# A change to a kernel

A Trainium2 kernel in raw Bass. Each change is traced through the code before it is run; then its result is given, and at the end why.

## The inputs

The reference program's inputs, by name, type and shape:

~~~text
x: float32 [2, 512, 1024]
ctx_4096: float32 [2, 1024, 1024]
L0_attn_Wqkv: float32 [1024, 768]
L0_attn_bqkv: float32 [768]
L0_attn_Wo: float32 [256, 1024]
L0_attn_bo: float32 [1024]
L0_xattn_x1_scale: float32 [1]
L0_xattn_x1_zp: float32 [1]
L0_xattn_x2_scale: float32 [1]
L0_xattn_x2_zp: float32 [1]
L0_ffn_c1_w: float32 [16, 1024]
L0_ffn_c2_w: float32 [3584, 16]
L0_ffn_w1: float32 [3584, 1024]
L0_ffn_w2t: float32 [3584, 1024]
~~~

## The kernel

This version passes the check below. Parts that the changes do not touch are left out, as marked.

~~~python
from contextlib import ExitStack
import concourse.bass as bass
from concourse import mybir
P = 128
F32 = mybir.dt.float32
F32R = mybir.dt.float32r
BF16 = mybir.dt.bfloat16
ALU = mybir.AluOpType
ACT = mybir.ActivationFunctionType
AX = mybir.AxisListType
KB = 1024
BANK = 512
U1_BANK = 4
RING = 6
EPS = 1e-5
WARM = 44
FLOOR = -2.0 ** 120
ROUND = 12582912.0
QMAX = 255.0
# ... lines 20 to 28 stand in the diff
    jobs += [("PT", 1, i) for i in range(4)]
    jobs += both("WO", 0) + both("WO", 1) + both("O", 1)
    for t in range(2, 6):
        jobs += both("WO", t)
    jobs += both("CB", 0) + both("WO", 6) + both("XA", 0) + both("WO", 7) + both("XA", 1) + both("CB", 1)
    for t in range(2, 7):
        jobs += both("XA", t)
    jobs += both("T3", 0) + both("T3", 1) + both("XA", 7)
    for t in range(2, 6):
        jobs += both("T3", t)
    jobs += [("U", 0)] + both("T3", 6) + both("T3", 7)
    return jobs
# ... lines 41 to 53 left out
HI_KINDS = ("T1", "Q", "V", "PT", "O", "T3")
def nth(*job):
    return JOBS.index(job)
def last_in(b):
    return max(n for n in range(NJ) if n % RING == b)
def nth_hi(*job):
# ... lines 60 to 66 stand in the diff
    TB = NT // NB
    KD = D // P
    HD = wqkv.shape[3]
    DC = HD // P
    RANK = c1.shape[2]
    SLOTS = P // RANK
    BLK = 64
    NG = c2.shape[0]
    GH = c2.shape[2]
    GJ = GH // P
    SB = TB * P
    SCALE = 1.0 / 16.0
    assert (D, NT, HD, GH, SB, HD ** 0.5) == (1024, 8, 256, BANK // 2, BANK, 1 / SCALE)
    base = (nc.sbuf_base + 31) // 32 * 32
    def at(name, kb, shape, dt):
        t = nc.alloc_sbuf_tensor_at(name, shape, dt, offset=base + int(kb * KB))
        size = 2 if dt == BF16 else 4
        for d in shape[1:]:
            size *= d
        assert base + int(kb * KB) + size <= nc.sbuf_usable_end, name
        return t
# ... lines 88 to 93 stand in the diff
    q_hi, q_lo, k_hi, k_lo, v_hi, v_lo = (
        [at(f"{n}{b}", 144 + 24 * b + 4 * i, [P, TB, HD] if n[0] == "v" else [P, DC, SB], F32R) for b in range(NB)]
        for i, n in enumerate(("q_hi", "q_lo", "k_hi", "k_lo", "v_hi", "v_lo")))
    xn = at("xn", 192, [P, 2, D], F32)
    ctx_raw = at("ctx_raw", 48, [P, 2, D], F32)
    ctx_slot = [ctx_raw[:, 0, :], ctx_raw[:, 1, :], xn[:, 0, :], xn[:, 1, :]]
    probs = at("probs", 56, [P, TB, SB], F32)
    q2 = [at("q2_0", 32, [P, KD, D], BF16), at("q2_1", 96, [P, KD, D], BF16)]
    pT_hi = at("pT_hi", 64, [P, TB, SB], F32R)
    pT_lo = at("pT_lo", 72, [P, TB, SB], F32R)
    oT_hi = [at(f"oT_hi{b}", kb, [P, DC, SB], F32R) for b, kb in enumerate((80, 56))]
    oT_lo = [at(f"oT_lo{b}", kb, [P, DC, SB], F32R) for b, kb in enumerate((84, 60))]
# ... lines 106 to 117 left out
    H = KD // 2
# ... lines 119 to 139 left out
    bo_b = at("bo_b", 200, [P, D], F32)
# ... lines 141 to 149 left out
    id_f = small("id_f", [P, P], F32)
# ... lines 151 to 159 left out
    rstd = small("rstd", [P, NT], F32)
    nmr = small("nmr", [P, NT], F32)
# ... lines 162 to 176 left out
    with ExitStack() as ctx:
# ... lines 178 to 181 left out
        row_sum = {rnd: score_bank[0][:, (4 + rnd) * NT:(5 + rnd) * NT] for rnd in (1, 2)}
        u_bank = [bank[nth("U", 0) % RING], bank[U1_BANK]]
        c1_wide = c1_raw[:, :, :].rearrange("p k (o r) -> p k o r", o=1)
        q1T_bank = bank[7][:, :].bitcast(BF16)
        def sem(name):
# ... lines 187 to 192 stand in the diff
        Wo_loaded = sem("Wo_loaded")
        c1_loaded = sem("c1_loaded")
        c2_loaded = sem("c2_loaded")
        r_loaded = [sem(f"r_loaded{i}") for i in range(4)]
        w2_loaded = [sem(f"w2_loaded{j}") for j in range(2)]
# ... lines 198 to 203 left out
        mm_done = sem("mm_done")
        hi_done = sem("hi_done")
        bank_free = sem("bank_free")
        vec = sem("vec")
        mv_done = sem("mv_done")
        mean_ready = sem("mean_ready")
        var_done = sem("var_done")
        normed3 = sem("normed3")
        eps_ready = sem("eps_ready")
        root_table = sem("root_table")
# ... lines 214 to 219 stand in the diff
        W_lo_done = sem("W_lo_done")
        bo_added = sem("bo_added")
        nbias_ready = sem("nbias_ready")
        exp_done = sem("exp_done")
        Wo_hi_done = sem("Wo_hi_done")
# ... lines 225 to 261 left out
        unit_done = sem("unit_done")
        unit_added = sem("unit_added")
        def job_bank(*job):
            return bank[nth(*job) % RING]
        def job_pair(kind, a):
# ... lines 267 to 272 stand in the diff
            return t if rnd == 1 else TB + t
        def value_halves(b, i):
            first, second = (bank[7], job_bank("V", b, i)) if (b, i) == (0, 0) else 2 * (job_bank("V", b, i),)
            return first[:, 0:HD], second[:, HD:2 * HD]
        NU = 2 * NT
# ... lines 278 to 312 left out
        def _(sp):
            def load_x(*tiles):
                for t in tiles:
                    sp.dma_start(x[:, t, :], x_in[t]).then_inc(x_loaded[t], 16)
            def load_W(i, *halves):
                for h in halves:
                    k = slice(h * KD // 2, (h + 1) * KD // 2)
                    sp.dma_start(W_raw[:, i, k, :], wqkv[i][:, k, :]).then_inc(W_loaded[i][h], 16)
            load_x(0, 1)
            load_W(W_ORDER[0], 0, 1)
            load_x(2, 3)
            load_W(W_ORDER[1], 0, 1)
            for dst, src in ((bqk_s[:, :], bqk), (bv_b[:, :], bv.partition_broadcast(P)),
                             (bo_b[:, :], bo.partition_broadcast(P))):
                sp.dma_start(dst, src).then_inc(bias_loaded, 16)
# ... lines 328 to 336 stand in the diff
                sp.dma_start(ctx_slot[i % 4], ctx_in[i]).then_inc(ctx_loaded[i % 4], 16)
            def load_r(g, i):
                r, a = divmod(i, 2)
                sp.dma_start(raws[i][:, :, :].rearrange("p k m -> p (k m)"),
                             w1[g * GJ + r][:, a * BANK:(a + 1) * BANK]).then_inc(r_loaded[i], 16)
            def load_w2(g, j):
                sp.dma_start(w2_raw[:, j, :], w2[g * GJ + j]).then_inc(w2_loaded[j], 16)
            def load_c2(g):
                for i in range(SLOTS):
                    sp.dma_start(c2_raw[RANK * i:RANK * (i + 1), :], c2[g]).then_inc(c2_loaded, 16)
            sp.wait_ge(mm_done, nth("V", 1, 1) + 1)
            sp.dma_start(c1_raw[:, :, :], c1).then_inc(c1_loaded, 16)
            sp.wait_ge(mm_done, nth("O", 1, 1) + 1)
# ... lines 350 to 353 left out
            sp.wait_ge(mm_done, nth("CB", 1, 1) + 1)
            load_c2(0)
            sp.wait_ge(c2_done, 1)
            load_c2(1)
            def next_group(g, last):
                sp.wait_ge(hid_done, g * 4 + 4)
                for i in (2, 3, 0, 1):
                    load_r(g + 1, i)
                if not last:
                    sp.wait_ge(c2_done, g + 2)
                    load_c2(g + 2)
                sp.wait_ge(unit_done, g * NU + NU)
# ... lines 366 to 370 left out
            for p in range(1, NU - 2, 2):
                t = tile_order(NG - 1)[p // 2]
                sp.wait_ge(unit_added, (NG - 1) * NU + p + 1)
                sp.dma_start(out[t], x[:, t, :]).then_inc(stored, 16)
            t = tile_order(NG - 1)[NT - 1]
            for n in range(2):
                c = slice(n * BANK, (n + 1) * BANK)
                sp.wait_ge(unit_added, (NG - 1) * NU + NU - 1 + n)
                sp.dma_start(out[t][:, c], x[:, t, c]).then_inc(stored, 16)
            sp.wait_ge(stored, 16 * (NT + 1))
        @block.gpsimd
        def _(pool):
            nc.gpsimd.memset(id_f[:, :], 0.0).then_inc(ident_zeroed, 1)
            pool.wait_ge(ident_zeroed, 1)
            nc.gpsimd.affine_select(out=id_f[:, :], in_=id_f[:, :], compare_op=ALU.not_equal, fill=1.0,
                                    base=0, pattern=[[-1, P]], channel_multiplier=1).then_inc(ident_ready, 1)
            for n, i in enumerate(W_ORDER):
                for h in range(2):
                    if (n, h) == (0, 0):
                        pool.wait_ge(V_hi_done, 1)
                    else:
                        pool.wait_ge(W_hi_done, 2 * n + h)
                    k = slice(h * KD // 2, (h + 1) * KD // 2)
# ... lines 394 to 402 stand in the diff
                        pool.wait_ge(bo_added, NT)
                    pool.wait_ge(q2_done, KD * (b + 1))
                else:
                    pool.wait_ge(summing, b * (KD - 2) + i - 1)
                add = q2_sum[b][:, :].bitcast(F32) if i > 1 else q2[b][:, 0, :]
                nc.gpsimd.tensor_tensor(q2_sum[b][:, :], add, q2[b][:, i, :],
                                        ALU.add).then_inc(q2_summed if i == KD - 1 else summing, 1)
            def cut_Wo():
                pool.wait_ge(Wo_hi_done, 1)
                nc.gpsimd.tensor_tensor(Wo_lo[:, :, :], Wo_raw[:, :, :], Wo_hi[:, :, :].bitcast(F32),
                                        ALU.subtract).then_inc(Wo_lo_done, 1)
            for i in range(NB * KD):
                pool.wait_ge(ctx_rounded, i + 1)
                if i == KD:
                    add_q2(0, 1)
                    add_q2(0, 2)
                    pool.wait_ge(mm_done, nth("Q", 1, 3) + 1)
                nc.gpsimd.tensor_scalar(q2[i // KD][:, i % KD, :], ctx_slot[i % 4], -(ROUND + CENTRE), 1.0,
                                        ALU.add, ALU.mult).then_inc(q2_done, 1)
# ... lines 422 to 427 left out
            add_q2(0, 7)
            pool.wait_ge(c1_hi_done, 1)
            odd = c1_cut[:, :, :, :].rearrange("p k (a s) r -> p k a s r", s=2)[:, :, :, 1, :]
            nc.gpsimd.tensor_tensor(odd, c1_wide.to_broadcast([P, KD, SLOTS // 2, RANK]), odd.bitcast(F32),
                                    ALU.subtract).then_inc(c1_done, 1)
# ... lines 433 to 439 stand in the diff
                pool.wait_ge(rstd_ready, nth_chain(2, t) + 1)
                if t >= 4:
                    pool.wait_ge(mm_done, nth("T3", t - 4, 1) + 1)
                nc.gpsimd.tensor_scalar(xn3[t % 4][:, :], x[:, t, :], rstd[:, t:t + 1], nmr[:, t:t + 1], ALU.mult,
                                        ALU.add).then_inc(normed3, 1)
            def lo_A(g, i, raw, hi, lo):
                pool.wait_ge(A_hi_done, cuts_before(g) + (i + 1))
                nc.gpsimd.tensor_tensor(lo[:, :, :], raw[:, :, :], hi[:, :, :].bitcast(F32), ALU.subtract).then_inc(A_lo_done, 1)
            def lo_w2(g, j):
                pool.wait_ge(w2_hi_done, g * GJ + (j + 1))
                nc.gpsimd.tensor_tensor(w2_lo[:, j, :], w2_raw[:, j, :], w2_hi[:, j, :].bitcast(F32), ALU.subtract).then_inc(w2_lo_done, 1)
# ... lines 451 to 473 left out
            def lo_T(n, half):
                pool.wait_ge(T_hi_done, 2 * (1, 2, 4, 3).index(n) + half + 1)
                k = slice(2 * half, 2 * half + 2)
                nc.gpsimd.tensor_tensor(T_lo[n][:, k, :], T_raw[n][:, k, :], T_hi[n][:, k, :].bitcast(F32),
                                        ALU.subtract).then_inc(T_lo_done, 1)
# ... lines 479 to 536 left out
        def _(act):
            def roots(rnd, t):
# ... lines 539 to 542 left out
                else:
                    act.wait_ge(mv_done, s.stop if rnd == 0 else NT + s.stop - TB)
                nc.scalar.activation(sdev[:, s], var[rnd][:, s] if on_act(rnd, t) else mv[:, s, 1], ACT.Sqrt, bias=eps,
                                     scale=4.0).then_inc(sdev_ready, 1)
            def variance(rnd, t):
# ... lines 548 to 551 left out
                nc.scalar.activation(spread[:, n % 2, :], x[:, t, :], ACT.Square, bias=mean32[rnd][:, t:t + 1],
                                     scale=1.0 / 32.0, accum_out=var[rnd][:, t:t + 1]).then_inc(var_done, 1)
            def norm(rnd, t):
                act.wait_ge(rstd_ready, nth_chain(rnd, t) + 1)
                if rnd == 0 and t >= 2:
                    act.wait_ge(mm_done, nth("T1", t - 2, 1) + 1)
                if rnd == 1 and t < 2:
                    act.wait_ge(q2_done, 2 * KD - 1 + t)
                if rnd == 1 and t >= 2:
                    act.wait_ge(q1_done, t - 1)
                dst = xn[:, t % 2, :]
                mul, add = (qmul, qadd) if rnd == 1 else (rstd, nmr)
                func = ACT.Relu if rnd == 1 else ACT.Identity
                nc.scalar.activation(dst, x[:, t, :], func, bias=add[:, t:t + 1],
                                     scale=mul[:, t:t + 1]).then_inc(normed, 1)
            def hi_T(rnd, t, h):
                job = ("T1" if rnd == 0 else "T3", t, h)
                act.wait_ge(mm_done, nth(*job) + 1)
# ... lines 570 to 575 stand in the diff
                nc.scalar.activation(W_hi[:, i, k, :], W_raw[:, i, k, :], ACT.Copy).then_inc(W_hi_done, 1)
            def hi_Q(b, c):
                act.wait_ge(mm_done, nth("Q", b, c) + 1)
                if b == 0 and c == 0:
                    act.wait_ge(bias_loaded, 48)
# ... lines 581 to 583 left out
                nc.scalar.activation(dst[:, c % DC, :], job_bank("Q", b, c)[:, :], ACT.Identity,
                                     bias=bqk_s[:, c:c + 1], scale=1.0).then_inc(hi_done, 1)
            def hi_V(b, i):
                act.wait_ge(vbias_added, 2 * b + i + 1)
                if (b, i) == (0, 0):
                    for s, pv in enumerate(value_halves(0, 0)):
                        last = nc.scalar.activation(v_hi[0][:, s, :], pv, ACT.Copy)
                    last.then_inc(hi_done, 1)
                    return
                nc.scalar.activation(v_hi[b][:, 2 * i:2 * i + 2, :],
                                     job_bank("V", b, i)[:, :].rearrange("p (t d) -> p t d", t=2),
                                     ACT.Copy).then_inc(hi_done, 1)
            def exp(b, i):
                n = b * TB + i
                act.wait_ge(nbias_ready, n + 1)
                if b == 0 and i == 0:
                    act.wait_ge(mm_done, nth("V", 0, 1) + 1)
                if b == 1:
                    act.wait_ge(mm_done, nth("PT", 0, i) + 1)
                nc.scalar.activation(probs[:, i, :], job_bank("S", b, i)[:, :], ACT.Exp, bias=nbias[:, n:n + 1],
                                     scale=SCALE, accum_out=psum_row[:, n:n + 1]).then_inc(exp_done, 1)
            def hi_PT(b, i):
                act.wait_ge(mm_done, nth("PT", b, i) + 1)
                nc.scalar.activation(pT_hi[:, :, i * P:(i + 1) * P],
                                     job_bank("PT", b, i)[:, :].rearrange("p (k m) -> p k m", k=TB),
                                     ACT.Copy).then_inc(hi_done, 1)
            def hi_O(b, c):
                act.wait_ge(mm_done, nth("O", b, c) + 1)
                nc.scalar.activation(oT_hi[b][:, c, :], job_bank("O", b, c)[:, :], ACT.Copy).then_inc(hi_done, 1)
            def scale_ctx(i):
                act.wait_ge(ctx_loaded[i % 4], 16 * (i // 4 + 1))
                nc.scalar.activation(ctx_slot[i % 4], ctx_slot[i % 4], ACT.Relu, bias=qp[:, 3:4],
                                     scale=inv2).then_inc(ctx_scaled, 1)
            def copy_q1T(t):
                act.wait_ge(q1T_done, t + 1)
                if t >= 2:
                    act.wait_ge(mm_done, nth("XA", t - 2, 1) + 1)
                nc.scalar.activation(q1T[:, t % 2, :, :], q1T_bank.rearrange("p (k m) -> p k m", k=KD),
                                     ACT.Copy).then_inc(q1T_copied, 1)
# ... lines 623 to 632 left out
            def hi_A(g, i, src, slot):
                nc.scalar.activation(slot[:, :, :], src[:, :, :], ACT.Copy).then_inc(A_hi_done, 1)
            def plain_hi(g, i):
                if i == 0:
                    if g == 0:
                        act.wait_ge(mm_done, nth("O", 1, 1) + 1)
# ... lines 639 to 642 left out
            def hi_w2(g, j):
                act.wait_ge(w2_loaded[j], g * 16 + 16)
                if isinstance(g, int) and g == 0:
                    act.wait_ge(mm_done, nth("XA", NT - 1, 1) + 1)
                nc.scalar.activation(w2_hi[:, j, :], w2_raw[:, j, :], ACT.Copy).then_inc(w2_hi_done, 1)
            def hi_T_sum(n, half):
                act.wait_ge(T_summing, {1: 3, 2: 8, 4: 12, 3: 17}[n] + {1: 3, 2: 2, 4: 2, 3: 3}[n] * half)
                k = slice(2 * half, 2 * half + 2)
                nc.scalar.activation(T_hi[n][:, k, :], T_raw[n][:, k, :], ACT.Copy).then_inc(T_hi_done, 1)
            def copy_p1(g):
                act.wait_ge(prod_done, fast(g, 4, 0))
                nc.scalar.activation(p1, bank[0][:, :], ACT.Copy).then_inc(p1_copied, 1)
            def hi_u(b):
                if b == 0:
                    act.wait_ge(mm_done, nth("U", 0) + 1)
                else:
                    act.wait_ge(u1_done, 1)
                nc.scalar.activation(u_stack[:, b * SB:(b + 1) * SB], u_bank[b][:, :], ACT.Copy).then_inc(u_hi_done, 1)
# ... lines 661 to 667 left out
            def both(f, *a):
                f(*a, 0)
                f(*a, 1)
# ... lines 671 to 674 left out
            norm(0, 0)
            norm(0, 1)
            both(hi_T, 0, 0)
            hi_W(W_ORDER[0], 1)
            both(hi_T, 0, 1)
            roots(0, 2)
            hi_W(W_ORDER[1], 0)
            norm(0, 2)
            norm(0, 3)
            both(hi_T, 0, 2)
            hi_W(W_ORDER[1], 1)
# ... lines 686 to 705 stand in the diff
            for i in range(4):
                scale_ctx(i)
            for c in range(4):
                hi_Q(1, c)
                scale_ctx(2 * c + 4)
                scale_ctx(2 * c + 5)
            hi_V(1, 0)
# ... lines 713 to 715 left out
            hi_V(1, 1)
            act.wait_ge(mm_done, nth("V", 1, 1) + 1)
            act.dma_start(Wo_raw[:, :, :], wo).then_inc(Wo_loaded, 16)
# ... lines 719 to 722 left out
            nc.scalar.activation(Wo_hi[:, :, :], Wo_raw[:, :, :], ACT.Copy).then_inc(Wo_hi_done, 1)
# ... lines 724 to 732 left out
            nc.scalar.activation(c1_cut[:, :, :, :], c1_wide.to_broadcast([P, KD, SLOTS, RANK]),
                                 ACT.Copy).then_inc(c1_hi_done, 1)
# ... lines 735 to 832 left out
        def _(dve):
            chained = [0]
            def link(ins, off=0):
                chained[0] += 1
                ins.then_inc(vec, 1)
                dve.wait_ge(vec, chained[0] + off)
            def free(ins):
                ins.then_inc(bank_free, 1)
            def stats_of(t, kind=None):
                for n in range(2):
                    if kind:
                        dve.wait_ge(bank_free, nth(kind, t, n) + 1)
                    ins = nc.vector.bn_stats(stats[:, t, 6 * n:6 * n + 6], x[:, t, n * BANK:(n + 1) * BANK])
                link(ins)
                nc.vector.bn_aggr(mv[:, t, :], stats[:, t, :]).then_inc(mv_done, 1)
            def mean_of(rnd, kind, t):
                dve.wait_ge(bank_free, nth(kind, t, 1) + 1)
                nc.vector.tensor_scalar(mean32[rnd][:, t:t + 1], row_sum[rnd][:, t:t + 1], -1.0 / (32 * D), None,
                                        ALU.mult).then_inc(mean_ready, 1)
            def norm_scale(rnd, t):
# ... lines 853 to 862 left out
                if rnd == 1:
                    nc.vector.tensor_scalar(qmul[:, s], rstd_ps[:, s], inv1, None, ALU.mult)
                    link(nc.vector.scalar_tensor_tensor(nmr_ps[:, s], mean, minus, rstd_ps[:, s], ALU.mult, ALU.mult))
                    nc.vector.tensor_scalar(qadd[:, s], nmr_ps[:, s], inv1, qp[:, 1:2], ALU.mult,
                                            ALU.add).then_inc(rstd_ready, 1)
                else:
                    nc.vector.reciprocal(rstd[:, s], root[:, s])
                    nc.vector.scalar_tensor_tensor(nmr[:, s], mean, minus, rstd_ps[:, s], ALU.mult,
                                                   ALU.mult).then_inc(rstd_ready, 1)
            def lo_T(rnd, t, halves=(0, 1)):
                for h in halves:
                    job = ("T1" if rnd == 0 else "T3", t, h)
                    dve.wait_ge(hi_done, nth_hi(*job) + 1)
                    k, m = slice(4 * h, 4 * h + 4), slice((t % TB) * P, (t % TB + 1) * P)
# ... lines 877 to 882 stand in the diff
                free(nc.vector.scalar_tensor_tensor(
                    lo[b][:, c % DC, :], job_bank("Q", b, c)[:, :], bqk_s[:, c:c + 1],
                    hi[b][:, c % DC, :].bitcast(F32), ALU.add, ALU.subtract))
            def lo_V(b, i):
                dve.wait_ge(mm_done, nth("V", b, i) + 1)
                if (b, i) == (0, 0):
                    for pv in value_halves(0, 0):
                        last = nc.vector.tensor_tensor(pv, pv, bv_b[:, :], ALU.add)
                    last.then_inc(vbias_added, 1)
                    dve.wait_ge(hi_done, nth_hi("V", 0, 0) + 1)
                    for s, pv in enumerate(value_halves(0, 0)):
                        last = nc.vector.tensor_tensor(v_lo[0][:, s, :], pv, v_hi[0][:, s, :].bitcast(F32), ALU.subtract)
                    free(last)
                    return
                pv = job_bank("V", b, i)[:, :].rearrange("p (t d) -> p t d", t=2)
                nc.vector.tensor_tensor(
                    pv, pv, bv_b[:, :].rearrange("p (o d) -> p o d", o=1).to_broadcast([P, 2, HD]),
                    ALU.add).then_inc(vbias_added, 1)
                dve.wait_ge(hi_done, nth_hi("V", b, i) + 1)
                free(nc.vector.tensor_tensor(v_lo[b][:, 2 * i:2 * i + 2, :], pv,
                                             v_hi[b][:, 2 * i:2 * i + 2, :].bitcast(F32), ALU.subtract))
            def maxima(b):
                for i in range(TB):
                    n = b * TB + i
                    dve.wait_ge(mm_done, nth("S", b, i) + 1)
                    link(nc.vector.reduce_max(smax[:, n:n + 1], job_bank("S", b, i)[:, :], AX.X))
                    nc.vector.tensor_scalar(nbias[:, n:n + 1], smax[:, n:n + 1], -SCALE, None,
                                            ALU.mult).then_inc(nbias_ready, 1)
# ... lines 911 to 925 left out
            def add_WO(t):
                dve.wait_ge(bo_added, t + 1)
                dve.wait_ge(mm_done, nth("WO", t, 1) + 1)
                if on_act(1, t):
                    nc.vector.scalar_tensor_tensor(x[:, t, :], job_pair("WO", t), pinv[:, t:t + 1], x[:, t, :], ALU.mult,
                                                   ALU.add, accum_out=row_sum[1][:, t:t + 1]).then_inc(bank_free, 2)
                    mean_of(1, "WO", t)
                else:
                    nc.vector.scalar_tensor_tensor(x[:, t, :], job_pair("WO", t), pinv[:, t:t + 1], x[:, t, :], ALU.mult,
                                                   ALU.add).then_inc(bank_free, 2)
            def round_ctx(i):
                r = ctx_slot[i % 4]
                dve.wait_ge(ctx_scaled, i + 1)
# ... lines 939 to 945 stand in the diff
                    dve.wait_ge(mm_done, nth("CB", b, n) + 1)
                    free(nc.vector.tensor_scalar(corr[:, b, n * BANK:(n + 1) * BANK], job_bank("CB", b, n)[:, :],
                                                 cs, None, ALU.mult))
            def row_biases():
                dve.wait_ge(q1_done, NT)
                nc.vector.tensor_scalar(rowbias[:, :], q1_sum[:, :], rb_mul, rb_add, ALU.mult,
                                        ALU.add).then_inc(rowbias_ready, 1)
            def add_XA(t):
                dve.wait_ge(corr_added, t + 1)
                dve.wait_ge(mm_done, nth("XA", t, 1) + 1)
                nc.vector.scalar_tensor_tensor(x[:, t, :], job_pair("XA", t), s12, x[:, t, :], ALU.mult, ALU.add,
                                               accum_out=row_sum[2][:, t:t + 1]).then_inc(bank_free, 2)
                mean_of(2, "XA", t)
            def lo_u(b):
                dve.wait_ge(u_hi_done, b + 1)
                for q in (1, 3):
                    quarter = slice(32 * q, 32 * q + 32)
                    lo = u_stack[quarter, b * SB:(b + 1) * SB]
                    ins = nc.vector.tensor_tensor(lo, u_bank[b][quarter, :], lo.bitcast(F32), ALU.subtract)
# ... lines 965 to 968 left out
            def cut_c2(g, off=0):
# ... lines 970 to 972 left out
                nc.vector.tensor_tensor(c2_stack[half, :], c2_raw[half, :], c2_stack[half, :].bitcast(F32),
                                        ALU.subtract).then_inc(c2_done, 1)
# ... lines 975 to 988 left out
            def lo_h(g, r, b):
                dve.wait_ge(h_hi_done, g * 4 + (c_order(g).index((r, b)) + 1))
                s = slice(b * SB, (b + 1) * SB)
                nc.vector.scalar_tensor_tensor(h_lo[:, r, s], bank[c_bank(g, r, b)][:, :], 0.0,
                                               h_hi[:, r, s].bitcast(F32), ALU.max, ALU.subtract).then_inc(h_lo_done, 1)
            def add_sum(dst, src, part):
                return nc.vector.tensor_tensor(dst, bank[src][:, :], part, ALU.add).then_inc(sum_done, 1)
# ... lines 996 to 1021 left out
            def add_unit(g, p):
# ... lines 1023 to 1025 left out
                if isinstance(g, int) and g == 0:
# ... lines 1027 to 1029 left out
                    nc.vector.scalar_tensor_tensor(x[:, t, c], bank[unit_banks(g)[p]][:, :], rowbias[:, t:t + 1],
                                                   x[:, t, c], ALU.add, ALU.add).then_inc(unit_added, 1)
                else:
                    nc.vector.tensor_tensor(x[:, t, c], bank[unit_banks(g)[p]][:, :], x[:, t, c],
                                            ALU.add).then_inc(unit_added, 1)
# ... lines 1035 to 1047 left out
            lo_T(0, 0, (0,))
            first_stats(3)
            lo_T(0, 0, (1,))
            norm_scale(0, 2)
            lo_T(0, 1)
            lo_T(0, 2)
            dve.wait_ge(bias_loaded, 48)
# ... lines 1055 to 1070 stand in the diff
            nc.vector.tensor_tensor(s12, qp[:, 0:1], qp[:, 2:3], ALU.mult)
            nc.vector.tensor_scalar(d1, qp[:, 1:2], -1.0, CENTRE, ALU.mult, ALU.add)
            link(nc.vector.tensor_scalar(d2, qp[:, 3:4], -1.0, CENTRE, ALU.mult, ALU.add))
            nc.vector.tensor_tensor(cs, s12, d1, ALU.mult)
            link(nc.vector.tensor_tensor(rb_mul, s12, d2, ALU.mult))
            nc.vector.scalar_tensor_tensor(rb_add, rb_mul, float(D), d1, ALU.mult, ALU.mult).then_inc(qp_ready, 1)
# ... lines 1077 to 1079 left out
            nc.vector.tensor_copy(id_b[:, :], id_f[:, :]).then_inc(id_b_ready, 1)
# ... lines 1081 to 1092 left out
            nc.vector.tensor_scalar(ones_r[:, :], id_f[:, :], 0.0, 1.0, ALU.mult, ALU.add).then_inc(ones_r_ready, 1)
# ... lines 1094 to 1210 left out
        def _(pe):
            def take_bank(*job):
                n = nth(*job)
                if n >= RING:
                    pe.wait_ge(bank_free, n - RING + 1)
            def made(*job):
                pe.wait_ge(bank_free, nth(*job) + 1)
            def split_mm(dst, pairs, between=lambda n: None, open_ended=False):
                for n, ((ah, al), (bh, bl)) in enumerate(pairs):
# ... lines 1220 to 1222 left out
                    last = nc.tensor.matmul(dst, al, bh, start=False, stop=n == len(pairs) - 1 and not open_ended)
                return last
            def transpose_norm(rnd, t):
                if rnd == 2:
                    pe.wait_ge(normed3, t + 1)
                else:
                    pe.wait_ge(normed, t + 1)
                for h in range(2):
                    job = ("T1" if rnd == 0 else "T3", t, h)
                    take_bank(*job)
                    for k in range(4):
                        c = slice((4 * h + k) * P, (4 * h + k + 1) * P)
# ... lines 1235 to 1240 stand in the diff
                for s in range(2):
                    if s == 0:
                        pe.wait_ge(V_hi_done, 1)
                    else:
                        take_bank("V", 0, 0)
                    pe.wait_ge(hi_done, nth_hi("T1", s, 1) + 1)
                    for k in range(KD):
                        if s == 0 and k == KD // 2:
                            pe.wait_ge(W_hi_done, 1)
                        nc.tensor.matmul(out[s], xT_hi[0][:, k, cols[s]], W_hi[:, 2, k, :], start=k == 0, stop=False)
                for h in range(2):
                    pe.wait_ge(W_lo_done, h + 1)
                    for s in range(2):
                        for k in range(h * KD // 2, (h + 1) * KD // 2):
                            nc.tensor.matmul(out[s], xT_hi[0][:, k, cols[s]], W_lo[:, 2, k, :], start=False, stop=False)
                for s in range(2):
                    made("T1", s, 1)
                    for k in range(KD):
                        last = nc.tensor.matmul(out[s], xT_lo[0][:, k, cols[s]], W_hi[:, 2, k, :], start=False,
                                                stop=k == KD - 1)
                    if s == 0:
                        between()
                last.then_inc(mm_done, 1)
            def project_qk(b, c):
                take_bank("Q", b, c)
                if b == 0:
                    pe.wait_ge(W_lo_done, 2 * W_ORDER.index(c // DC) + 2)
                m = slice((c % DC) * P, (c % DC + 1) * P)
                split_mm(job_bank("Q", b, c)[:, :],
                         [((W_hi[:, c // DC, k, m], W_lo[:, c // DC, k, m]), (xT_hi[b][:, k, :], xT_lo[b][:, k, :]))
                          for k in range(KD)]).then_inc(mm_done, 1)
            def project_v(b, i, halfway=lambda: None):
                take_bank("V", b, i)
                def second_half(n):
                    if n == KD // 2:
                        pe.wait_ge(W_lo_done, 2)
                for s in range(2):
# ... lines 1278 to 1283 left out
                    last = split_mm(job_bank("V", b, i)[:, s * HD:(s + 1) * HD],
                                    [((xT_hi[b][:, k, m], xT_lo[b][:, k, m]), (W_hi[:, 2, k, :], W_lo[:, 2, k, :]))
                                     for k in range(KD)], second_half)
                last.then_inc(mm_done, 1)
            def scores(b, i):
# ... lines 1289 to 1292 left out
                split_mm(job_bank("S", b, i)[:, :],
                         [((q_hi[b][:, c, m], q_lo[b][:, c, m]), (k_hi[b][:, c, :], k_lo[b][:, c, :]))
                          for c in range(DC)]).then_inc(mm_done, 1)
            def transpose_probs(b, i):
                take_bank("PT", b, i)
                pe.wait_ge(exp_done, b * TB + i + 1)
                for k in range(TB):
                    last = nc.tensor.transpose(job_bank("PT", b, i)[:, k * P:(k + 1) * P],
                                               probs[:, i, k * P:(k + 1) * P], id_f[:, :])
                last.then_inc(mm_done, 1)
            def mix_values(b, c):
# ... lines 1304 to 1307 left out
                split_mm(job_bank("O", b, c)[:, :],
                         [((v_hi[b][:, k, m], v_lo[b][:, k, m]), (pT_hi[:, k, :], pT_lo[:, k, :]))
                          for k in range(TB)]).then_inc(mm_done, 1)
            def project_out(t):
# ... lines 1312 to 1316 left out
                for n in range(2):
                    take_bank("WO", t, n)
                    c = slice(n * BANK, (n + 1) * BANK)
                    split_mm(job_bank("WO", t, n)[:, :],
                             [((oT_hi[t // TB][:, d, m], oT_lo[t // TB][:, d, m]), (Wo_hi[:, d, c], Wo_lo[:, d, c]))
                              for d in range(DC)]).then_inc(mm_done, 1)
# ... lines 1323 to 1329 left out
            def transpose_q1(t):
# ... lines 1331 to 1333 left out
                for k in range(KD):
                    last = nc.tensor.transpose(q1T_bank[:, k * P:(k + 1) * P], q1[:, t % 4, k * P:(k + 1) * P],
                                               id_b[:, :])
                last.then_inc(q1T_done, 1)
            def quantised_product(t):
# ... lines 1339 to 1343 left out
                for n in range(2):
                    take_bank("XA", t, n)
                    for k in range(KD):
                        last = nc.tensor.matmul(job_bank("XA", t, n)[:, :], q1T[:, t % 2, k, :],
# ... lines 1348 to 1350 left out
            def rank_projection(b, between=lambda n: None):
# ... lines 1352 to 1358 left out
                for k in range(KD):
                    between(k)
                    for part in (xT_hi, xT_lo):
                        last = nc.tensor.matmul(u_bank[b][:, :], c1_cut[:, k].rearrange("p s r -> p (s r)"),
# ... lines 1363 to 1365 left out
            def score_pair(g, n):
# ... lines 1367 to 1378 left out
                for s in range(2):
                    t = 2 * pair_order(g)[n] + s
                    last = nc.tensor.matmul(score_bank[n % 2][:, s * GH:(s + 1) * GH], u_stack[:, t * P:(t + 1) * P],
                                            c2_stack[:, :], start=True, stop=True)
                last.then_inc(score_done, 1)
            def product(dst, hi, lo, B, first, closed=False, between=lambda n: None):
                B_hi, B_lo = B
                for k in range(H):
# ... lines 1387 to 1389 left out
                    last = nc.tensor.matmul(dst, lo[:, k, :], B_hi[:, k, :], start=False, stop=closed and k == H - 1)
                return last
            def hidden_mask(g, r, b, alone=False):
                pe.wait_ge(pick_ready, g * PAIRS + (pair_order(g).index(2 * b + 1) + 1))
                for i in range(TB):
                    last = nc.tensor.matmul(bank[c_bank(g, r, b)][:, i * P:(i + 1) * P],
# ... lines 1396 to 1457 left out
            def outputs(g, last_group=False):
                for p in range(NU):
# ... lines 1460 to 1466 left out
                    for j in range(GJ):
# ... lines 1468 to 1471 left out
                        last = nc.tensor.matmul(dst, h_lo[:, j, m], w2_hi[:, j, c], start=False, stop=j == GJ - 1)
                    last.then_inc(unit_done, 1)
                    if not last_group and p in (1, 4, 9, 13):
                        score_pair(g + 1, (1, 4, 9, 13).index(p))
            pe.wait_ge(ident_ready, 1)
            for i in range(WARM):
                nc.tensor.transpose(bank[7][:, (i % 4) * P:(i % 4 + 1) * P], id_f[:, :], id_f[:, :])
            transpose_norm(0, 0)
# ... lines 1480 to 1497 stand in the diff
            project_v(1, 1)
            for i in range(TB):
                transpose_probs(0, i)
            for i in range(TB):
# ... lines 1502 to 1562 left out
def kernel(x, ctx_4096, L0_attn_Wqkv, L0_attn_bqkv, L0_attn_Wo, L0_attn_bo, L0_xattn_x1_scale, L0_xattn_x1_zp,
# ... lines 1564 to 1568 left out
    wqkv, bqkv = np.asarray(L0_attn_Wqkv), np.asarray(L0_attn_bqkv)
    B, S, D = x.shape
    HD = D // 4
    nt, kd, ni = B * S // P, D // P, L0_ffn_w1.shape[0] // P
    c1, c2, w1, w2 = (np.asarray(a) for a in (L0_ffn_c1_w, L0_ffn_c2_w, L0_ffn_w1, L0_ffn_w2t))
# ... lines 1574 to 1579 stand in the diff
        "bv": bqkv[2 * HD:],
        "wo": np.asarray(L0_attn_Wo).reshape(HD // P, P, D).transpose(1, 0, 2),
        "bo": np.asarray(L0_attn_bo),
        "s1": np.asarray(L0_xattn_x1_scale), "z1": np.asarray(L0_xattn_x1_zp),
        "s2": np.asarray(L0_xattn_x2_scale), "z2": np.asarray(L0_xattn_x2_zp),
        "c1": c1.T.reshape(kd, P, rank).transpose(1, 0, 2),
        "c2": c2.reshape(-1, BANK // 2, rank).transpose(0, 2, 1),
        "w1": w1.reshape(ni, P, kd, P).transpose(0, 3, 2, 1).reshape(ni, P, D),
        "w2": w2.reshape(ni, P, D),
# ... lines 1589 to 1596 left out
~~~

## The check

Each version is built for the chip and then run in the instruction-level simulator with its race detector on. The run must end, and the outputs must be finite and agree with the reference within bounds. A version can fail by a data race, a semaphore race, a deadlock, NaN or inf, wrong values, a read of memory that it has not written, or a refusal by the build. The simulator fills memory that was never written with NaN and refuses most reads of bytes that still belong to an earlier tile. The race detector takes semaphore waits and drains, with what follows from them, as order. Queue order serves between TensorE's matmuls and transposes, except in the row-tile case below; on another engine it does not order a compute instruction's write after an earlier compute instruction's read, whatever the distance. It also counts as data races, when nothing orders them, two engines on one PSUM bank and 32-partition quadrant, reads included; two matmuls from different row tiles of one tiling mode into one bank and quadrant; and two Pool instructions in which different Q7 cores both read or both write the same 16 partitions, the cores being counted from each operand's start partition. A wait on an engine's compute instruction covers its earlier compute instructions. Most reads of SBUF or PSUM bytes last written under another tensor's name are refused, padding included.

## Change 1, to the kernel above

~~~diff
--- before.py
+++ after.py
@@ -20,9 +20,8 @@
 CENTRE = 128.0
 def job_order():
     both = lambda kind, a: [(kind, a, 0), (kind, a, 1)]
-    jobs = both("T1", 0) + both("T1", 1) + both("T1", 2) + [("V", 0, 0)] + both("T1", 3) + [("V", 0, 1)]
-    jobs += [("Q", 0, 0), ("Q", 0, 1)] + both("T1", 4) + [("Q", 0, 2)] + both("T1", 5)
-    jobs += [("Q", 0, 3)] + both("T1", 6) + both("T1", 7)
+    jobs = both("T1", 0) + both("T1", 1) + both("T1", 2) + [("V", 0, 0)] + both("T1", 3)
+    jobs += [("Q", 0, 0), ("R", 0), ("Q", 0, 1), ("R", 1), ("Q", 0, 2), ("Q", 0, 3), ("V", 0, 1)]
     jobs += [("S", 0, i) for i in range(4)]
     jobs += [("Q", 1, c) for c in range(4)] + both("V", 1)
     jobs += [("PT", 0, i) for i in range(4)] + [("S", 1, i) for i in range(4)] + both("O", 0)
@@ -60,7 +59,7 @@
     return sum(j[0] in HI_KINDS for j in JOBS[:nth(*job)])
 def nth_chain(rnd, t):
     return next(n for n, (r, first, count) in enumerate(CHAINS) if r == rnd and first <= t < first + count)
-def decoder_layer(nc, x_in, ctx_in, wqkv, bqk, bv, wo, bo, s1, z1, s2, z2, c1, c2, w1, w2, out):
+def decoder_layer(nc, x_in, xT_in, ctx_in, wqkv, bqk, bv, wo, bo, s1, z1, s2, z2, c1, c2, w1, w2, out):
     D = x_in.shape[2]
     NT = x_in.shape[0]
     NB = 2
@@ -88,6 +87,7 @@
     x = at("x", 0, [P, NT, D], F32)
     xT_hi = [at(f"xT_hi{b}", 32 + 32 * b, [P, KD, SB], F32R) for b in range(NB)]
     xT_lo = [at(f"xT_lo{b}", 48 + 32 * b, [P, KD, SB], F32R) for b in range(NB)]
+    xT_raw = at("xT_raw", 80, [P, KD, SB], F32)
     W_hi = at("W_hi", 96, [P, 3, KD, HD], F32R)
     W_lo = at("W_lo", 120, [P, 3, KD, HD], F32R)
     W_raw = at("W_raw", 168, [P, 3, KD, HD], F32)
@@ -187,6 +187,7 @@
             return ctx.enter_context(nc.semaphore(name))
         x_loaded = [sem(f"x_loaded{t}") for t in range(NT)]
         W_loaded = [[sem(f"W_loaded{i}_{h}") for h in range(2)] for i in range(3)]
+        xT_loaded = sem("xT_loaded")
         bias_loaded = sem("bias_loaded")
         qp_loaded = sem("qp_loaded")
         ctx_loaded = [sem(f"ctx_loaded{i}") for i in range(4)]
@@ -214,6 +215,9 @@
         sdev_ready = sem("sdev_ready")
         rstd_ready = sem("rstd_ready")
         normed = sem("normed")
+        xT_normed = sem("xT_normed")
+        xT_hi_done = sem("xT_hi_done")
+        xT_lo_done = sem("xT_lo_done")
         vbias_added = sem("vbias_added")
         W_hi_done = sem("W_hi_done")
         V_hi_done = sem("V_hi_done")
@@ -267,6 +271,8 @@
             n = nth(kind, a, 0) % RING
             assert n % 2 == 0 and nth(kind, a, 1) == nth(kind, a, 0) + 1
             return banks[:, n * BANK:(n + 2) * BANK]
+        def token_pair(p, h):
+            return (slice(None), slice(4 * h, 4 * h + 4), slice(2 * p * P, 2 * (p + 1) * P))
         def on_act(rnd, t):
             return rnd == 2 or rnd == 1 and t < TB
         def nth_var(rnd, t):
@@ -328,9 +334,10 @@
             load_x(4, 5)
             load_W(W_ORDER[2], 0, 1)
             load_x(6, 7)
+            sp.dma_start(xT_raw[:, :, :], xT_in).then_inc(xT_loaded, 16)
             for i, src in enumerate((s1, z1, s2, z2)):
                 sp.dma_start(qp[:, i:i + 1], src.partition_broadcast(P)).then_inc(qp_loaded, 16)
-            sp.wait_ge(mm_done, nth("T1", 7, 1) + 1)
+            sp.wait_ge(mm_done, nth("V", 0, 1) + 1)
             for i in range(NB * KD):
                 if i >= 4:
                     sp.wait_ge(q2_done, i - 3)
@@ -394,9 +401,24 @@
                     nc.gpsimd.tensor_tensor(W_lo[:, i, k, :], W_raw[:, i, k, :], W_hi[:, i, k, :].bitcast(F32),
                                             ALU.subtract).then_inc(W_lo_done, 1)
             pool.wait_ge(bias_loaded, 48)
-            for t in range(NT):
-                pool.wait_ge(normed, t + 1)
-                nc.gpsimd.tensor_tensor(x[:, t, :], x[:, t, :], bo_b[:, :], ALU.add).then_inc(bo_added, 1)
+            def add_bo(*tiles):
+                for t in tiles:
+                    if t < TB:
+                        pool.wait_ge(normed, t + 1)
+                    else:
+                        pool.wait_ge(mv_done, t + 1)
+                    nc.gpsimd.tensor_tensor(x[:, t, :], x[:, t, :], bo_b[:, :], ALU.add).then_inc(bo_added, 1)
+            def lo_xT(p):
+                for h in range(2):
+                    pool.wait_ge(xT_hi_done, 2 * p + h + 1)
+                    at_pair = token_pair(p, h)
+                    nc.gpsimd.tensor_tensor(xT_lo[1][at_pair], xT_raw[at_pair], xT_hi[1][at_pair].bitcast(F32),
+                                            ALU.subtract).then_inc(xT_lo_done, 1)
+            add_bo(0, 1, 2, 3)
+            lo_xT(0)
+            add_bo(4)
+            lo_xT(1)
+            add_bo(5, 6, 7)
             def add_q2(b, i):
                 if i == 1:
                     if b == 0:
@@ -433,7 +455,7 @@
             for i in range(1, KD):
                 add_q2(1, i)
             def add_corr(t):
-                pool.wait_ge(normed, NT + t + 1)
+                pool.wait_ge(normed, TB + t + 1)
                 pool.wait_ge(bank_free, nth("CB", t // TB, 1) + 1)
                 nc.gpsimd.tensor_tensor(x[:, t, :], x[:, t, :], corr[:, t // TB, :], ALU.add).then_inc(corr_added, 1)
             def norm3(t):
@@ -570,6 +592,14 @@
                 nc.scalar.activation(
                     xT_hi[t // TB][:, 4 * h:4 * h + 4, (t % TB) * P:(t % TB + 1) * P],
                     job_bank(*job)[:, :].rearrange("p (k m) -> p k m", k=4), ACT.Copy).then_inc(hi_done, 1)
+            def hi_xT(p):
+                for h in range(2):
+                    if h == 0:
+                        act.wait_ge(xT_normed, p + 1)
+                    else:
+                        act.wait_ge(bank_free, nth("R", p) + 1)
+                    at_pair = token_pair(p, h)
+                    nc.scalar.activation(xT_hi[1][at_pair], xT_raw[at_pair], ACT.Copy).then_inc(xT_hi_done, 1)
             def hi_W(i, h):
                 act.wait_ge(W_loaded[i][h], 16)
                 k = slice(h * KD // 2, (h + 1) * KD // 2)
@@ -686,20 +716,14 @@
             hi_V(0, 0)
             both(hi_T, 0, 3)
             both(hi_W, W_ORDER[2])
-            hi_V(0, 1)
             roots(0, 4)
-            norm(0, 4)
-            norm(0, 5)
             hi_Q(0, 0)
             hi_Q(0, 1)
-            both(hi_T, 0, 4)
-            norm(0, 6)
+            hi_xT(0)
             hi_Q(0, 2)
-            both(hi_T, 0, 5)
-            norm(0, 7)
+            hi_xT(1)
             hi_Q(0, 3)
-            both(hi_T, 0, 6)
-            both(hi_T, 0, 7)
+            hi_V(0, 1)
             for i in range(TB):
                 exp(0, i)
             act.wait_ge(qp_ready, 1)
@@ -877,6 +901,18 @@
                     free(nc.vector.tensor_tensor(
                         xT_lo[t // TB][:, k, m], job_bank(*job)[:, :].rearrange("p (k m) -> p k m", k=4),
                         xT_hi[t // TB][:, k, m].bitcast(F32), ALU.subtract))
+            def norm_xT(p):
+                dve.wait_ge(mm_done, nth("R", p) + 1)
+                dve.wait_ge(xT_loaded, 16)
+                row = job_bank("R", p)[:, :].rearrange("p (s o m) -> p s o m", s=2, o=1)
+                scale, shift = (row[:, s].to_broadcast([P, 4, 2 * P]) for s in range(2))
+                for h in range(2):
+                    part = xT_raw[token_pair(p, h)]
+                    link(nc.vector.tensor_tensor(part, part, scale, ALU.mult))
+                    last = nc.vector.tensor_tensor(part, part, shift, ALU.add)
+                    if h == 0:
+                        last.then_inc(xT_normed, 1)
+                free(last)
             def lo_Q(b, c):
                 dve.wait_ge(hi_done, nth_hi("Q", b, c) + 1)
                 hi, lo = (q_hi, q_lo) if c < DC else (k_hi, k_lo)
@@ -939,7 +975,7 @@
                 nc.vector.tensor_scalar(r, r, QMAX, ROUND, ALU.min, ALU.add).then_inc(ctx_rounded, 1)
             def round_q1(t):
                 r = xn[:, t % 2, :]
-                dve.wait_ge(normed, NT + t + 1)
+                dve.wait_ge(normed, TB + t + 1)
                 nc.vector.tensor_scalar(r, r, QMAX, ROUND, ALU.min, ALU.add).then_inc(q1_rounded, 1)
             def copy_CB(b):
                 for n in range(2):
@@ -1055,16 +1091,14 @@
             lo_V(0, 0)
             lo_T(0, 3)
             first_stats(4, 5, 6, 7)
-            lo_V(0, 1)
             norm_scale(0, 4)
             lo_Q(0, 0)
+            norm_xT(0)
             lo_Q(0, 1)
-            lo_T(0, 4)
+            norm_xT(1)
             lo_Q(0, 2)
-            lo_T(0, 5)
             lo_Q(0, 3)
-            lo_T(0, 6)
-            lo_T(0, 7)
+            lo_V(0, 1)
             dve.wait_ge(qp_loaded, 64)
             nc.vector.reciprocal(inv1, qp[:, 0:1])
             nc.vector.reciprocal(inv2, qp[:, 2:3])
@@ -1235,6 +1269,15 @@
                         src = xn3[t % 4][:, c] if rnd == 2 else xn[:, t % 2, c]
                         last = nc.tensor.transpose(job_bank(*job)[:, k * P:(k + 1) * P], src, id_f[:, :])
                     last.then_inc(mm_done, 1)
+            def spread_rows(p):
+                pe.wait_ge(rstd_ready, nth_chain(0, TB) + 1)
+                take_bank("R", p)
+                for s, rows in enumerate((rstd, nmr)):
+                    for i in range(2):
+                        t, c = TB + 2 * p + i, (2 * s + i) * P
+                        last = nc.tensor.transpose(job_bank("R", p)[:, c:c + P],
+                                                   rows[:, t:t + 1].to_broadcast([P, P]), id_f[:, :])
+                last.then_inc(mm_done, 1)
             def first_values(between):
                 out = value_halves(0, 0)
                 cols = [slice(s * P, (s + 1) * P) for s in range(2)]
@@ -1480,18 +1523,16 @@
             transpose_norm(0, 1)
             first_values(lambda: transpose_norm(0, 2))
             transpose_norm(0, 3)
+            project_qk(0, 0)
+            spread_rows(0)
+            project_qk(0, 1)
+            spread_rows(1)
+            project_qk(0, 2)
+            project_qk(0, 3)
             project_v(0, 1)
-            project_qk(0, 0)
-            project_qk(0, 1)
-            transpose_norm(0, 4)
-            project_qk(0, 2)
-            transpose_norm(0, 5)
-            project_qk(0, 3)
-            transpose_norm(0, 6)
-            transpose_norm(0, 7)
             for i in range(TB):
                 scores(0, i)
-            made("T1", NT - 1, 1)
+            pe.wait_ge(xT_lo_done, 4)
             for c in range(4):
                 project_qk(1, c)
             project_v(1, 0)
@@ -1574,6 +1615,7 @@
     rank = c1.shape[0]
     laid = {
         "x_in": x.reshape(nt, P, D),
+        "xT_in": x[1].T.reshape(kd, P, S).transpose(1, 0, 2),
         "ctx_in": ctx.reshape(B * kd, P, D),
         "wqkv": wqkv.reshape(kd, P, 3, HD).transpose(2, 1, 0, 3),
         "bqk": bqkv[:2 * HD].reshape(2 * HD // P, P).T,
~~~

### Trace

1. The hunks in order.
- Job list: T1 of tiles 4 to 7 goes, ("R", 0) and ("R", 1) come, and V(0,1) moves behind Q(0,3). This touches PSUM banks and all counts taken from `nth`.
- Signature: `xT_in` is added.
- SBUF: `xT_raw` at 80 KiB, [P, 8, 512] F32.
- Semaphores: `xT_loaded`, `xT_normed`, `xT_hi_done`, `xT_lo_done`.
- `token_pair`: k half h, columns 256p to 256p+255.
- SP: one DMA into `xT_raw`; the context loads now wait for V(0,1).
- Pool: `add_bo` waits on `mv_done` for t >= 4; `lo_xT` writes `xT_lo[1]`; `add_corr` counts `normed` from TB.
- ACT: `hi_xT` added; norm and hi_T of tiles 4 to 7 removed; `hi_V(0, 1)` moved last.
- DVE: `norm_xT` added; `round_q1` count changed; lo_T of tiles 4 to 7 removed; `lo_V(0, 1)` moved last.
- PE: `spread_rows` added; the Q projections of batch 0 now stand before `project_v(0, 1)`; `made("T1", NT - 1, 1)` becomes `pe.wait_ge(xT_lo_done, 4)`.
- Host: `xT_in` laid out.

2. Job numbers. New list: T1(0) 0,1; T1(1) 2,3; T1(2) 4,5; V(0,0) 6; T1(3) 7,8; Q(0,0) 9; R(0) 10; Q(0,1) 11; R(1) 12; Q(0,2) 13; Q(0,3) 14; V(0,1) 15; S(0,0) 16. The old list put S(0,0) at 22. The shift is 6, which equals RING, so every later job keeps its bank. The parity assert of `job_pair` therefore holds as before.

3. Do the counters follow this order on each engine? PE issues Q00, R0, Q01, R1, Q02, Q03, V01. DVE frees lo_Q00, norm_xT(0), lo_Q01, norm_xT(1), lo_Q02, lo_Q03, lo_V01. ACT raises `hi_done` for Q00, Q01, Q02, Q03, V01, and R is not in HI_KINDS. All three agree with JOBS.

4. Do the new waits form a cycle? R0 takes its bank at `bank_free` >= 5, and the rows need `norm_scale(0, 4)`, which precedes `lo_Q(0, 0)` on DVE. `roots(0, 4)` precedes `hi_Q(0, 0)` on ACT and depends on `mv_done` from the stats. `hi_xT(0)` waits for `xT_normed` 1, whose DVE producer needs R0 only, and then for `bank_free` 11, R0's own release. PE reaches Q02 with `bank_free` >= 8. `hi_xT(1)` needs norm_xT(1), behind lo_Q01, which needs hi_Q01, already issued on ACT. No cycle appears.

5. Does `xT_raw` collide? It has 8*512*4 = 16384 bytes, 80 to 96 KiB, exactly the range of `xT_lo[1]` (48 + 32 = 80). The write of `xT_lo[1][at_pair]` reads `xT_raw[at_pair]` at the same addresses, element for element. `lo_xT` waits for `xT_hi_done` 2p+h+1, so ACT has read that part. The other parts keep the name `xT_raw` until their own turn. PE then reads `xT_lo[1]` after `xT_lo_done` 4, under the name that wrote it. The printed alias `oT_hi0` at 80 is a later tensor. This closes.

6. Are the operands of `norm_xT` legal? `part` is SBUF and `scale` or `shift` is PSUM, so there is one PSUM tensor input, within the limit the Trainium skill's PSUM page gives for VectorE. Shapes: the row bank is 2*256 columns, and each half is broadcast over 4 k's. `link` stands between the multiply and the add. `spread_rows` transposes a column repeated 128 times, so each output row holds the 128 token values; R's columns are rstd of two tiles and then nmr of two tiles. This gives x*rstd + nmr per token, the value the old path normalised to.

7. `add_bo` for t = 4 waits for `mv_done` 5. The bn_stats reads precede bn_aggr through `link`, so adding to x is ordered behind them. Only tiles 0 to 3 are normalised from x in round 0, and four `normed` increments remain, which matches `TB + t + 1` in round 1.

8. Context loads overwrite 48 to 56 KiB (`xT_lo[0]`) and xn. They wait for V(0,1), the last batch 0 projection on PE. PE completes matmuls in program order, so all Q reads of `xT_lo[0]` are covered. This closes.

9. The moved `project_v(0, 1)` now has to be examined for the order it used to supply. New PE order: `transpose_norm(0, 3)`, then `project_qk(0, 0)`. The latter reads `(xT_hi[b][:, k, :], xT_lo[b][:, k, :])`, all 512 columns, tile 3's 384 to 511 included. Who writes those? ACT `hi_T(0, 3)` and DVE `lo_T(0, 3)`, both after the transposes reach PSUM. Which wait covers them?

10. The waits in `project_qk(0, 0)` are `take_bank("Q", 0, 0)` and `W_lo_done`. With n = 9, `take_bank` waits for `bank_free` >= 9 - 6 + 1 = 4, which covers T1(0) and T1(1) only. lo_T(0, 3) supplies releases number 8 and 9, so `bank_free` >= 9 would be needed. Earlier PE waits are lower still: T1(3,0) takes >= 2, T1(3,1) takes >= 3, and `first_values` uses `made("T1", 1, 1)`, which is >= 4.

11. Could `W_lo_done` bring the order indirectly? V's weights are index 2 and come first. If W index 0 is second, the wait is 4, met by Pool after `W_hi_done` 3. That increment is `hi_W(W_ORDER[1], 1)`, which ACT issues before `hi_T(0, 3)`. If it is third, the wait is 6 and ACT's later hi_W would cover `hi_T(0, 3)`, but neither ACT's hi_W nor Pool's subtraction waits for DVE's `lo_T(0, 3)`. So `xT_lo[0]` for tile 3 stays unordered either way.

12. In the old order, `project_v(0, 1)` stood between `transpose_norm(0, 3)` and the Q jobs and reads tile 3's `xT_hi` and `xT_lo`. Its lines 1278 to 1283 are left out, so its exact wait cannot be quoted. In the new order it runs after Q(0,3), and any wait there comes too late for Q(0,0). `project_qk` itself is printed whole. Three lines of `split_mm` are left out; it is given no job or tile, and its `between` does nothing by default in this call.

13. Would a later Q hide it? Q(0,1) at n = 11 waits for `bank_free` 6, and R(0) for 5, still below 9, and both come after Q(0,0). Queue order on PE cannot order ACT or DVE writes. On DVE, lo_T(0, 3) also sits behind lo_V(0, 0) and behind ACT's hi_T(0, 3), so the read can come before the write.

14. Weighing: banks, counters, aliasing and the arithmetic of the new path close. The read of `xT_lo[0]` columns 384 to 511 by Q(0,0), against the DVE write in `lo_T(0, 3)`, has no ordering wait on any schedule. An early read could also meet unwritten memory, but the missing order itself holds whatever the timing. The forecast is a data race between PE and DVE, and probably also with ACT on `xT_hi[0]`.

Verdict before the run: it fails with a data race (chance of passing: 6 in 100).

### Result

The version failed with a data race.

~~~text
RaceCondition: Single-core race (core 0)
READ(xT_hi0_50) without proper synchronization with prior op WRITE(xT_hi0_50) which is Activation instruction #20, but this READ is only synchronized with Activation instructions through #17.
Prior Instruction I-680 : ACT Activation wait:S[mm_done]>=8 out=[dt.float32r@xT_hi0_50_set+384:[[4096, 128], [512, 4], [1, 128]]] in=[dt.float32@bank_set+512:[[4096, 128], [1, 512]], 0, 1, 0] func=ActivationFunctionType.Copy  update:S[hi_done]++1
Current Instruction I-2254 :  PE Matmult wait:S[W_lo_done]>=4 out=[dt.float32@bank_set+1536:[[4096, 128], [1, 512]]] in=[dt.float32r@xT_hi0_50_set:[[4096, 128], [1, 512]], dt.float32r@W_hi_55_set:[[6144, 128], [1, 128]]] start_tensor_calc=True stop_tensor_calc=False tile_size=(128, 128) tile_position=(0, 0) 
~~~

## Trying a fix

Steps 9 to 11 found this fault, and step 14 its ACT side. The PE Matmult waiting for `W_lo_done` 4 is Q(0,0); ACT #20, waiting for `mm_done` 8, is `hi_T(0, 3)`'s first half. A PE wait for T1(3,1)'s release, `bank_free` 9, is missing.

~~~diff
--- before.py
+++ after.py
@@ -1524,4 +1524,5 @@
             first_values(lambda: transpose_norm(0, 2))
             transpose_norm(0, 3)
+            made("T1", TB - 1, 1)
             project_qk(0, 0)
             spread_rows(0)
~~~

`made("T1", TB - 1, 1)` waits for `bank_free` 9. DVE gives that release in `lo_T(0, 3)`, after waiting for ACT's `hi_done`, so both parts of tiles 0 to 3 are ordered before Q(0,0). Those producers need only PE work already issued, so no cycle arises. The remaining risk is a second fault in the new `xT_raw` path or behind left-out lines; its printed waits and counts agree, so passing is likely. Chance of passing: 84 in 100.

The patched version passed the check.

The run confirms that the added wait orders Q(0,0) and uncovers no second fault; the patched version was not run on a chip. The patch cures the fault and keeps the whole change. The matmuls with k below 4 need only the first half, release 8, but now wait for 9. The `between` of `split_mm`, whose call stands in left-out lines, could probably place the second wait at k == 4.

## Why change 1 failed

The deciding rule, from the Trainium skill's architecture overview, is that engines run in parallel and only semaphores order them. In the passing kernel `project_v(0, 1)` stood in front and reads tile 3; its wait, in left-out lines, presumably protected Q(0,0). A chip could read stale or unwritten columns; timing might hide it (not run).

The trace in hindsight. The forecast was right. Steps 10 and 11 decided it. Recounting finds two slips, without effect. Step 4 says that the DVE producer of `xT_normed` 1 needs R0 only, but `norm_xT(0)` also waits for `xT_loaded` 16 and stands behind `lo_Q(0, 0)`; neither closes a cycle. Step 10 calls the earlier PE waits lower still, but `made("T1", 1, 1)` in `first_values` asks for 4, the same as `take_bank` for Q(0,0). Step 11 left open whether W index 0 stands second or third; the message's `W_lo_done` >= 4 settles second, so ACT's write of `xT_hi[0]` is certainly unordered, where step 14 called it only probable. The missing order against DVE's write of `xT_lo[0]` follows from the code, but the message does not report it; the patched version has neither. Step 12 rested on left-out lines of `project_v`. Step 7 used `first_stats`, also left out. The pass of the patched version agrees with steps 2 to 8 in the simulator.

To carry over. When jobs are reordered on one engine, list for the job moved to the front every operand column's writer and recount its own waits and those that stand before it on that engine in the new order; a wait inside the job that used to precede it no longer protects it.
